# A change to a kernel

A Trainium2 kernel in raw Bass. Each change is traced through the code before it is run; then its result is given, and at the end why.

## The inputs

The reference program's inputs, by name, type and shape:

~~~text
x: float32 [4, 256, 256]
cond_2048: float32 [4, 256]
L0_cond_W_emb: float32 [256, 512]
L0_cond_b_emb: float32 [512]
L0_cond_g_norm: float32 [256]
L0_cond_W_qkv: float32 [256, 768]
L0_cond_g_q: float32 [16]
L0_cond_g_k: float32 [16]
L0_cond_W_out: float32 [256, 256]
L0_attn_W_qkv: float32 [256, 768]
L0_attn_W_out: float32 [256, 256]
L0_attn_b_out: float32 [256]
L0_ffn_w_gate: float32 [256, 1024]
L0_ffn_w_up: float32 [256, 1024]
L0_ffn_w_down: float32 [1024, 256]
L1_cond_W_ih: float32 [256, 768]
L1_cond_W_hh: float32 [256, 768]
L1_cond_b_ih: float32 [768]
L1_cond_b_hh: float32 [768]
L1_attn_w_qkv: float32 [256, 768]
L1_attn_w_o: float32 [256, 256]
L1_cond2_rms_weight: float32 [256]
L1_cond2_Wk: float32 [256, 256]
L1_cond2_Wo: float32 [256, 256]
L1_cond2_ln_gamma: float32 [256]
L1_cond2_ln_beta: float32 [256]
L1_ffn_Wr: float32 [256, 1]
L1_ffn_br: float32 [1]
L1_ffn_W1: float32 [256, 1024]
L1_ffn_b1: float32 [1024]
L1_ffn_W2: float32 [1024, 256]
L1_ffn_b2: float32 [256]
~~~

## The kernel

This version passes the check below. Parts that the changes do not touch are left out, as marked.

~~~python
from contextlib import ExitStack
import numpy as np
import concourse.bass as bass
from concourse import mybir
ALU = mybir.AluOpType
ACT = mybir.ActivationFunctionType
AX = mybir.AxisListType
F32 = mybir.dt.float32
BF16 = mybir.dt.bfloat16
I32 = mybir.dt.int32
P = 128
B, S, D = 4, 256, 256
NH, HD = 16, 16
KC = D // P
ST = S // P
TOK = B * S
NT = TOK // P
FF = 1024
FC = FF // P
HC = NH * 32 // P
NBLK = 8
# ... lines 22 to 29 left out
C_BASE = C_PART + KC
C_ROT = C_BASE + NT
C_ALL = C_ROT + ST * 2 * 2 * HD
# ... lines 33 to 52 left out
def build(nc, d, out):
    ctx = ExitStack()
    with ctx:
        def sb(name, shape, dt=F32):
            return ctx.enter_context(nc.sbuf_tensor(name, shape, dt))
        def psum(name, shape=(P, 512), dt=F32):
            return ctx.enter_context(nc.psum_tensor(name, list(shape), dt))
        def sem(name):
            return ctx.enter_context(nc.semaphore(name))
        cst = sb("cst", [P, C_ALL])
# ... lines 63 to 66 left out
        w_out2 = sb("w_out2", [P, KC, D])
        w_gate = sb("w_gate", [P, KC, FF])
# ... lines 69 to 75 stand in the diff
        up_flat = w_qkv1[:, :, :].rearrange("p k n -> p (k n)")
        w_up = [up_flat[:, 512 * n:512 * (n + 1)] for n in range(3)] + [w_out1[:, :, :].rearrange("p k n -> p (k n)")]
        w_out3 = sb("w_out3", [P, KC, D])
# ... lines 79 to 87 left out
        xT = sb("xT", [P, KC, TOK])
# ... lines 89 to 91 left out
        big_flat = big[:, :, :].rearrange("p a b -> p (a b)")
        g_tok = [big_flat[:, 4096 + 512 * k:4608 + 512 * k] for k in range(2)]
# ... lines 94 to 100 stand in the diff
        work = sb("work", [P, 6144])
        npair = work[:, 4096:5248]
        g_row = [a.rearrange("p (u g n) -> p u g n", u=32, g=2) for a in (big_flat[:, 0:4096], grids[:, :])]
        def part(at, *shape):
            n = int(np.prod(shape))
# ... lines 106 to 112 stand in the diff
        ssq = sb("ssq", [P, ST, 2 * NH])
        nrm = sb("nrm", [P, ST, 2 * NH])
        rq = sb("rq", [P, ST, 2 * NH])
        half = sb("half", [P, ST * 2 * NH])
        tmp = part(1024, ST, 2 * D)
        qkp = sb("qkp", [P, ST, 2 * NH, 32])
        qT = sb("qT", [P, HC, S])
# ... lines 120 to 127 stand in the diff
        sums = sb("sums", [P, NT])
        rstd = sb("rstd", [P, NT])
        adaA = sb("adaA", [P, KC, B])
        adaB = sb("adaB", [P, KC, B])
# ... lines 132 to 138 stand in the diff
        gmax = sb("gmax", [P, 3])
# ... lines 140 to 142 left out
        ident16 = sb("ident16", [P, P], BF16)
# ... lines 144 to 151 left out
        vs = [v_sb, work[:, 2048:3072].rearrange("p (t h e) -> p t h e", t=ST, e=VW)]
        kTs = [shared[:, 1024 * n:1024 * (n + 1)].rearrange("p (g s) -> p g s", g=HC) for n in range(2)]
        qTs = [qT, shared[:, 2048:3072].rearrange("p (g s) -> p g s", g=HC)]
        qRs = [shared[:, 3072 + S * n:3072 + S * (n + 1)] for n in range(2)]
# ... lines 156 to 161 stand in the diff
        later16 = sb("later16", [P, P], BF16)
        ix = grid
        ix1 = grid
        hid, sgm, kept = (work[:, FF * n:FF * (n + 1)] for n in range(3))
# ... lines 166 to 178 left out
        ld_x = sem("ld_x")
        ld_c = sem("ld_c")
        ld_w1 = sem("ld_w1")
        ld_g = sem("ld_g")
        rd_pe, rd_act, rd_dve, rd_pool = sem("rd_pe"), sem("rd_act"), sem("rd_dve"), sem("rd_pool")
        dve_step, act_step, pool_step = sem("dve_step"), sem("act_step"), sem("pool_step")
# ... lines 185 to 200 stand in the diff
            "const inv y yv e ev qk v8 t tc split proj x").split())
        (e_grid, e_gm, e_xg, e_xgc, e_gate, e_up, e_gc, e_uc, e_hid, e_kept0, e_kept1, e_tr, e_trc, e_dn, e_x2, p_step, gm_step) = (sem("e_" + n) for n in (
# ... lines 203 to 209 stand in the diff
            "wtc ks kr aexp yT rs8 fxc wexp gelu pe dve").split())
        in_order = (("wt", 2), ("x3", 4), ("keys", 1), ("srow", 1), ("attb", 1), ("proj", 1), ("y", 4), ("lb", 1), ("wrow", 1), ("fx", 1), ("selT", 1),
                    ("h1", 2), ("twc", 1), ("ol", 1), ("sc", 4))
        before = {n: sum(c for _, c in in_order[:k]) for k, (n, _) in enumerate(in_order)}
# ... lines 214 to 219 left out
        brT = sb("brT", [P, KC, B * NBLK])
# ... lines 221 to 246 left out
        def next_round(eng, n):
            for s in (rd_pe, rd_act, rd_dve, rd_pool):
                eng.wait_ge(s, n)
        def end_round(eng, last, n, rd):
            eng.wait_ge(last, n)
            eng.sem_inc(rd, 1)
# ... lines 253 to 392 stand in the diff
            def done(self, ins):
                self.n += 1
                ins.then_inc(self.s, 1)
                self.eng.wait_ge(self.s, self.n0 + self.n)
        def phase1_pe(pe):
            def qk_in(b, t):
                for k in range(KC):
                    mm = nc.tensor.matmul((pX, pY)[t][:, :], xnT[:, k, b * S + t * P:b * S + (t + 1) * P], w_qkv1[:, k, 0:2 * D],
                                          start=(k == 0), stop=(k == KC - 1), skip_group_check=True)
                mm.then_inc(a_qkv, 1)
            def v_in(b):
                for t in range(ST):
                    for k in range(KC):
                        mm = nc.tensor.matmul(pR[:, t * D:(t + 1) * D], xnT[:, k, b * S + t * P:b * S + (t + 1) * P], w_qkv1[:, k, 2 * D:3 * D],
                                              start=(k == 0), stop=(k == KC - 1), skip_group_check=True)
                mm.then_inc(a_qkv, 1)
            def heads_in(b, side, half):
# ... lines 410 to 420 left out
                for c in range(2):
                    for t in range(ST):
                        h0 = side * NH + 4 * (2 * half + c)
# ... lines 424 to 426 left out
            def scores(b, g):
                G = 4 * b + g
# ... lines 429 to 443 left out
            def rows_again(b, g):
                G = 4 * b + g
# ... lines 446 to 460 left out
            def by_key(b, g):
                G = 4 * b + g
# ... lines 463 to 490 left out
            def out_cols(b):
                pe.wait_ge(a_on, b + 1)
                for c in range(KC):
                    for t in range(ST):
                        mm = nc.tensor.transpose(pR[:, c * S + t * P:c * S + (t + 1) * P], o_sb[:, t, c * P:(c + 1) * P], ident)
                mm.then_inc(a_ot, 1)
# ... lines 497 to 595 left out
            def qk_out(b, t):
                act.wait_ge(a_qkv, 3 * b + t + 1)
                if b and t == 0:
                    act.wait_ge(a_qkn, 2 * b)
                nc.scalar.copy(tmp[:, t, :], (pX, pY)[t][:, :]).then_inc(a_qkvc, 1)
            def v_out(b):
                act.wait_ge(a_qkv, 3 * b + 3)
                nc.scalar.copy(vs[b % 2][:, :, :, 0:HD], pR[:, :].rearrange("p (t h e) -> p t h e", t=ST, e=HD)).then_inc(a_qkvc, 1)
            def out_of_groups(b, n):
                act.wait_ge(a_v, 4 * b + 2 * n + 2)
                nc.scalar.copy(oq[:, 2 * n:2 * n + 2, :].rearrange("p g s -> p (g s)"), pO[:, :]).then_inc(a_oqc, 1)
            def out_cols_out(b):
                act.wait_ge(a_ot, 3 * b + 3)
                nc.scalar.copy(oT[:, :, :].rearrange("p a b -> p (a b)"), pR[:, :]).then_inc(a_otc, 1)
# ... lines 610 to 702 left out
        def phase1_dve(v, n0):
# ... lines 704 to 711 left out
            def heads_out(b):
                v.wait_ge(a_t, 4 * b + 1)
                nc.vector.tensor_scalar(qTs[b % 2][:, 0:2, :].rearrange("p a b -> p (a b)"), pX[:, :], g_col[:, 0:1], None, ALU.mult).then_inc(a_t0c, 1)
                v.wait_ge(a_t, 4 * b + 2)
                nc.vector.tensor_copy(kTs[b % 2][:, 0:2, :].rearrange("p a b -> p (a b)"), pY[:, :]).then_inc(a_t0c, 1)
# ... lines 717 to 752 left out
            for b in range(B):
                for g in range(4):
                    G = 4 * b + g
# ... lines 756 to 795 left out
        def phase2_pe(pe):
# ... lines 797 to 831 left out
            def by_key(H):
                b, h = divmod(H, NH)
                g, j = divmod(h, 4)
                G = H // 4
# ... lines 836 to 869 left out
            def out_cols(b):
                pe.wait_ge(a_on, B + 2 * b + 2)
                for c in range(KC):
                    for t in range(ST):
                        mm = nc.tensor.transpose(pX[:, c * S + t * P:c * S + (t + 1) * P], o_sb[:, t, c * P:(c + 1) * P], ident)
                mm.then_inc(a_ot, 1)
# ... lines 876 to 932 left out
            def heads_out(b, side):
                act.wait_ge(p_t, 2 * b + side + 1)
                nc.scalar.copy((qT16s, kT16s)[side][b % 2].rearrange("p g s -> p (g s)"), pX.bitcast(BF16)).then_inc(p_tc, 1)
            def out_of_groups(b, n):
                act.wait_ge(a_v, Q + 4 * b + 2 * n + 2)
                if n == 0 and b:
                    act.wait_ge(a_ot, 3 * B + 3 * (b - 1) + 2)
                nc.scalar.copy(oq[:, 2 * n:2 * n + 2, :].rearrange("p g s -> p (g s)"), pR[:, :]).then_inc(a_oqc, 1)
# ... lines 941 to 944 left out
            def out_cols_out(b):
                act.wait_ge(a_ot, 3 * B + 3 * b + 3)
                nc.scalar.copy(oT[:, :, :].rearrange("p a b -> p (a b)"), pX[:, :]).then_inc(a_otc, 1)
# ... lines 948 to 985 left out
        def exps(b, q0, q1):
            return e16s[b % 2].rearrange("p (t n) -> p t n", t=ST)[:, :, D * q0:D * q1]
        def phase2_pool(pool):
# ... lines 989 to 1009 left out
            def split(G):
# ... lines 1011 to 1037 left out
            pool.wait_ge(p_qk, B)
            for a in g_row:
# ... lines 1040 to 1046 stand in the diff
            def exponents(b, q0, q1, done):
                e, y = exps(b, q0, q1), of_batch(b, q0, q1)
                if b >= 2:
                    v.wait_ge((p_qk, p_v8)[q0 == 2], b - 1)
                chain.done(nc.vector.tensor_scalar(e.bitcast(I32), y.bitcast(I32), EXP_BITS, None, ALU.bitwise_and))
                return nc.vector.tensor_scalar(e, e, 2.0 ** -6, 1.5 * 2.0 ** 20, ALU.max, ALU.mult).then_inc(done, 1)
            def top(H):
# ... lines 1054 to 1057 left out
                nc.vector.tensor_reduce(nraw[:, :, h], bank[H % 3].rearrange("p (t k) -> p t k", t=ST), AX.X, ALU.max, negate=True).then_inc(a_max, 1)
            def rows_out(G):
                v.wait_ge(a_r, Q + G + 1)
                if G >= 2:
                    v.wait_ge(a_k, Q + 4 * G - 4)
                nc.vector.tensor_copy(qR16s[G % 2], pY.bitcast(BF16)[:, 0:S]).then_inc(a_re, 1)
            def out_normalised(b, t):
# ... lines 1065 to 1071 left out
            def projected_out(b):
# ... lines 1073 to 1368 left out
        def pruned_pool(pool, chain, tile, n):
# ... lines 1370 to 1386 left out
            for e in range(4):
# ... lines 1388 to 1394 stand in the diff
                nc.gpsimd.memset(a[:, :], 0.0).then_inc(g_row0, 1)
# ... lines 1396 to 1398 left out
            for tile in range(TILES):
                if tile + 2 < TILES:
                    for n in range(2):
                        multiplied(pool, nc.gpsimd, chain, tile + 2, n)
# ... lines 1403 to 1413 stand in the diff
                for c in range(KC):
                    a = nc.gpsimd.tensor_copy(hist[:, tile, c, :, :], src[:, c])
# ... lines 1416 to 1422 stand in the diff
                v.wait_ge(e_dn, 2 * tile + m + 1)
                nc.vector.tensor_tensor(of_tile(xT[:, m, :], tile), by_token((bank_b, bank_d)[m][:, 0:P]),
                                        of_tile(xT[:, m, :], tile), ALU.add).then_inc(e_x2, 1)
            def rows_out(tile, n):
                if n == 0:
                    v.wait_ge(g_gi, tile + 1)
                return nc.vector.tensor_tensor(g_tok[tile % 2][:, P * n:P * (n + 1)], bank_a[:, P * n:P * (n + 1)],
                                               bias_rz[:, P * n:P * (n + 1)], ALU.add).then_inc(g_gd, 1)
            def keep_h(t):
                h = every(h_ring[:, h_at(t):h_at(t) + 24], 2, 3)
                return nc.vector.tensor_tensor(nzh[:, :].rearrange("p (x e) -> p x e", e=3)[:, :, 1:3], h.unsqueeze(2).broadcast_to([P, 8, 2]),
                                               signs[:, :].unsqueeze(1).broadcast_to([P, 8, 2]), ALU.mult).then_inc(g_zh, 1)
# ... lines 1435 to 1484 left out
                    keep_h(t + 1)
# ... lines 1486 to 1570 stand in the diff
            for bank, w in ((pM[0], wk), (pM[1], wo)):
# ... lines 1572 to 1576 left out
            tiles = lambda src: [(n, t, c, src[:, c, (2 * n + t) * P:(2 * n + t + 1) * P]) for n in range(4) for t in range(2) for c in range(KC)]
# ... lines 1578 to 1635 left out
            for t in range(NT):
                mm = nc.tensor.matmul(banks[t // 2][:, (t % 2) * D:(t % 2 + 1) * D], selT[:, t, :], xw[:, :], start=True, stop=True,
                                      skip_group_check=True)
# ... lines 1639 to 1766 left out
        def _(sp):
# ... lines 1768 to 1802 left out
            for k in range(KC):
                for n in range(2):
                    sp.dma_start(w_up[2 * k + n], d["L0_ffn_w_up"][k * P:(k + 1) * P, n * 512:(n + 1) * 512]).then_inc(ld_ud, 16)
            sp.dma_start(w_hh[:, :, :, :].rearrange("p k g n -> p k (g n)"), rows(d["L1_cond_W_hh"])).then_inc(ld_hh, 16)
            sp.wait_ge(e_xg, B)
            sp.dma_start(wk, rows(d["L1_cond2_Wk"])).then_inc(ld_f, 16)
            sp.dma_start(wo, rows(d["L1_cond2_Wo"])).then_inc(ld_f, 16)
            sp.wait_ge(g_row0, 2)
            for tile in range(TILES):
                sp.wait_ge(g_gd, 4 * tile + 4)
# ... lines 1813 to 1815 left out
            sp.wait_ge(e_gate, 2 * TILES)
# ... lines 1817 to 1823 stand in the diff
                sp.wait_ge(f_dve, from_dve("out", n + 1))
                sp.dma_start(o_d[:, 2 * n:2 * n + 2, :], lx[:, 2 * n:2 * n + 2, :]).then_inc(s_out, 16)
            sp.wait_ge(s_out, 16 * 4)
        @block.tensor
        def _(pe):
# ... lines 1829 to 1837 left out
            for n in range(8):
                src, c, hf = (x_tok, xr_tok)[n // 4], n // 2 % 2, n % 2
# ... lines 1840 to 1945 left out
~~~

## The check

Each version is built for the chip and then run in the instruction-level simulator with its race detector on. The run must end, and the outputs must be finite and agree with the reference within bounds. A version can fail by a data race, a semaphore race, a deadlock, NaN or inf, wrong values, a read of memory that it has not written, or a refusal by the build. The simulator fills memory that was never written with NaN and refuses most reads of bytes that still belong to an earlier tile.

## Change 1, to the kernel above

~~~diff
--- before.py
+++ after.py
@@ -69,7 +69,6 @@
         shared = sb("shared", [P, 4 * HC * S])
         w_kt = shared[:, 0:KC * FF].rearrange("p (c n) -> p c n", c=KC)
         w_down = shared[:, KC * FF:].rearrange("p (c n) -> p c n", c=FC)
-        kz = [shared[:, j * HC * S:(j + 1) * HC * S].rearrange("p (c n) -> p c n", c=HC) for j in range(4)]
         w_ih = sb("w_ih", [P, KC, 3 * D])
         w_hh = w_qkv2[:, :, :].rearrange("p k (g n) -> p k g n", g=3)
         w_qkv3 = w_qkv1
@@ -94,7 +93,6 @@
         xnT = sb("xnT", [P, KC, TOK])
         RING, TILE, TILES, G2_DMAS = 64, 32, S // 32, 16
         xn_flat = xnT[:, :, :].rearrange("p c n -> p (c n)")
-        hist = xn_flat.rearrange("p (t c b u) -> p t c b u", t=TILES, c=KC, b=B)
         xg = xn_flat.rearrange("p (t c n) -> p t c n", t=TILES, c=KC)
         grids = sb("grids", [P, 4 * B * S])
         grid, x0, wt0, wt1 = (grids[:, B * S * n:B * S * (n + 1)].rearrange("p (b s) -> p b s", b=B) for n in range(4))
@@ -106,7 +104,6 @@
             names = "abc"[:len(shape)]
             lhs = " ".join(names)
             return work[:, at:at + n].rearrange(f"p ({lhs}) -> p {lhs}", **dict(zip(names, shape)))
-        aT = sb("aT", [P, KC, S])
         oT = sb("oT", [P, KC, S])
         yT = sb("yT", [P, KC, S])
         sq = part(0, ST, 2 * D)
@@ -120,8 +117,9 @@
         VW = 32
         v_sb = sb("v_sb", [P, ST, NH, VW])
         probs_b = sb("probs_b", [P, 4, 512])
+        hist_flat = probs_b[:, :, :].rearrange("p a b -> p (a b)")
+        hist = hist_flat.rearrange("p (c b t u) -> p t c b u", t=TILES, c=KC, b=B)
         prob = [work[:, 3072 + 512 * k:3584 + 512 * k] for k in range(4)] + [probs_b[:, k, :] for k in range(4)]
-        by_q = prob[5:8]
         oq = part(5120, NH // 4, S)
         rinv = sb("rinv", [P, ST, NH])
         o_sb = sb("o_sb", [P, ST, D])
@@ -132,7 +130,6 @@
         banks8 = psum("banks8", (P, 8 * 512))
         bank = [banks8[:, 512 * k:512 * (k + 1)] for k in range(8)]
         pS, pT, pO, pM = bank[0:2], bank[2:4], bank[4], bank[5:8]
-        pSQ, pSK, pOV = pM, pS, (pT[1], pO)
         ident = cst[:, C_ID:C_ID + P]
         amax = sb("amax", [P, B * ST, 3])
         amax3 = sb("amax3", [P, 3])
@@ -156,6 +153,16 @@
         quads = [work[:, 3072:5120], probs_b[:, :, :].rearrange("p a b -> p (a b)")]
         quad_s = banks8[:, 0:2048]
         pR, pX, pY = pM
+        big_end = big_flat[:, 5120:6144]
+        c_qkp = [qkp, shared[:, 0:KC * FF].rearrange("p (t h e) -> p t h e", t=ST, e=32)]
+        c_vs = [v_sb, big_end.rearrange("p (t h e) -> p t h e", t=ST, e=VW)]
+        c_kT = [grids[:, 1024 * n:1024 * (n + 1)].rearrange("p (g s) -> p g s", g=HC) for n in range(2)]
+        c_qT = [qT, grids[:, 2048:3072].rearrange("p (g s) -> p g s", g=HC)]
+        c_qR = [grids[:, 3072 + S * n:3072 + S * (n + 1)] for n in range(2)]
+        c_p = [work[:, 1536 * n:1536 * (n + 1)].rearrange("p (j x) -> p j x", j=4) for n in range(2)]
+        raw = part(3072, ST, 2 * D)
+        turned = part(4096, ST, 2 * D)
+        quad_c = quad_s.rearrange("p (j x) -> p j x", j=4)
         zero8 = sb("zero8", [P, ST, 4])
         nraw = sb("nraw", [P, ST, NH])
         zero16 = sb("zero16", [P, 512], BF16)
@@ -185,16 +192,13 @@
         zero_ok = sem("zero_ok")
         s_sums, s_rstd, s_xr, s_ada, s_adat = sem("s_sums"), sem("s_rstd"), sem("s_xr"), sem("s_ada"), sem("s_adat")
         s_xt, s_xtc = sem("s_xt"), sem("s_xtc")
-        s_vcp, s_ms, s_qkn = (sem(n) for n in ("s_vcp", "s_ms", "s_qkn"))
+        s_ms = sem("s_ms")
         (a_s, a_max, a_r, a_re, a_k, a_exp, a_v, a_oqc, a_ot, a_on, a_otc, a_qkv, a_qkvc, a_sq, a_ms, a_qkn, a_t, a_t0c, a_tq1c, a_tk1c,
          a_q2, a_q2x, a_q2c, a_w, a_wotc, a_wpc, a_root, a_rq) = (sem("a_" + n) for n in (
             "s max r re k exp v oqc ot on otc qkv qkvc sq ms qkn t t0c tq1c tk1c q2 q2x q2c w wotc wpc root rq").split())
-        s_qkt, s_qktc_a, s_qktc_d = sem("s_qkt"), sem("s_qktc_a"), sem("s_qktc_d")
-        s_score, s_max, s_exp, s_pv, s_ova, s_ovb, s_ovt = (sem(n) for n in ("s_score", "s_max", "s_exp", "s_pv", "s_ova", "s_ovb", "s_ovt"))
-        s_o, s_ot, s_otc, s_proj = (sem(n) for n in ("s_o", "s_ot", "s_otc", "s_proj"))
+        (c_s, c_m, c_r, c_re, c_k, c_e, c_v, c_oqc, c_ot, c_on, c_otc, c_pj, c_x, c_qkv, c_qc, c_vc, c_rot, c_t, c_tc, c_td) = (sem("c_" + n) for n in (
+            "s m r re k e v oqc ot on otc pj x qkv qc vc rot t tc td").split())
         s_out = sem("s_out")
-        s_ptr, s_ptc = sem("s_ptr"), sem("s_ptc")
-        s_rinv = sem("s_rinv")
         ld_b, ld_ud, ld_w2 = sem("ld_b"), sem("ld_ud"), sem("ld_w2")
         s_am, s_gmax = sem("s_am"), sem("s_gmax")
         (p_const, p_inv, p_y, p_yv, p_e, p_ev, p_qk, p_v8, p_t, p_tc, p_split, p_proj, p_x) = (sem("p_" + n) for n in (
@@ -203,7 +207,6 @@
             "grid gm xg xgc gate up gc uc hid kept0 kept1 tr trc dn x2 pstep gmstep").split())
         e_kept = (e_kept0, e_kept1)
         ld_hh, ld_w3, ld_f, g_zero, g_zero5 = sem("ld_hh"), sem("ld_w3"), sem("ld_f"), sem("g_zero"), sem("g_zero5")
-        s_stage3, s_qkv3 = sem("s_stage3"), sem("s_qkv3")
         g_h, g_hist, g_rm, g_nm, g_zm, g_tr, g_tn, g_tz, g_sr, g_sz, g_th, g_pn, g_zh, g_gi, g_ni, g_gd, g_nd, g_act, g_g2, g_sdr, g_sdn, g_sdz, g_open, g_row0 = (sem("g_" + n) for n in (
             "h hist rm nm zm tr tn tz sr sz th pn zh gi ni gd nd act g2 sdr sdn sdz open row0").split())
         (f_wtc, f_ks, f_kr, f_aexp, f_yT, f_rs8, f_fxc, f_wexp, f_gelu, f_pe, f_dve) = (sem("f_" + n) for n in (
@@ -253,140 +256,8 @@
         def keep_warm(n, bank):
             for _ in range(n):
                 nc.tensor.matmul(bank[:, :], zero16[:, 0:P], zero16[:, :], start=True, stop=True, skip_group_check=True)
-        def attn_pe(pe, i, ahead):
-            n0, w0 = i * NH, i * NH
-            def scores(h):
-                if h < 4:
-                    pe.wait_ge(s_qktc_d, i * 5 + (h + 2))
-                if h == 8:
-                    pe.wait_ge(s_qktc_a, i * 2 + 2)
-                c, k = h // 4, kz[h % 4]
-                for t in range(ST):
-                    tile, o = slice(t * P, (t + 1) * P), t * S
-                    n = P * (t + 1)
-                    nc.tensor.matmul(pSQ[h % 3][:, o:o + n], qT[:, c, tile], k[:, c, 0:n], start=True, stop=False, skip_group_check=True)
-                    mm = nc.tensor.matmul(pSQ[h % 3][:, o + t * P:o + (t + 1) * P], ident16[:, :], later16[:, :], start=False, stop=True, skip_group_check=True)
-                mm.then_inc(s_score, 1)
-            def turn(h):
-                pe.wait_ge(s_exp, n0 + (h + 1))
-                if h == 0:
-                    pe.wait_ge(s_qktc_a, i * 2 + 1)
-                if h >= 2:
-                    pe.wait_ge(s_ptc, w0 + (h - 1))
-                for kt in range(ST):
-                    for qt in range(kt, ST):
-                        o = kt * S + (qt - kt) * P
-                        mm = nc.tensor.transpose(pSK[h % 2][:, o:o + P], by_q[h % 3][:, qt * S + kt * P:qt * S + (kt + 1) * P], ident)
-                mm.then_inc(s_ptr, 1)
-            def values(g):
-                pe.wait_ge(s_ptc, w0 + (4 * g + 4))
-                for kt in range(ST):
-                    q0 = kt * P
-                    for j in range(4):
-                        h = 4 * g + j
-                        mm = nc.tensor.matmul(pOV[g // 2][32 * j:32 * j + 32, (g % 2) * S + q0:(g % 2 + 1) * S], v_sb[:, kt, h, :],
-                                              prob[h % 5][:, kt * S:(kt + 1) * S - q0], start=(kt == 0), stop=(kt == ST - 1),
-                                              skip_group_check=True)
-                mm.then_inc(s_pv, 1)
-            for h in range(NH + 3):
-                if h >= 3:
-                    turn(h - 3)
-                if h < NH:
-                    scores(h)
-                if h >= 8 and h % 4 == 0:
-                    values(h // 4 - 2)
-            ahead(0)
-            values(NH // 4 - 1)
-            ahead(1)
-            for n in range(2):
-                pe.wait_ge((s_ova, s_ovb)[n], i + 1)
-                for g in (2 * n, 2 * n + 1):
-                    for t in range(ST):
-                        mm = nc.tensor.transpose(pSK[t][:, g * P:(g + 1) * P], oq[:, g, t * P:(t + 1) * P], ident)
-            mm.then_inc(s_ovt, 1)
-        def attn_act(act, i):
-            n0, g0, w0 = i * NH, i * (NH // 4), i * NH
-            for h in range(NH):
-                act.wait_ge(s_max, n0 + (h + 1))
-                if h >= 3:
-                    act.wait_ge(s_ptr, w0 + (h - 2))
-                for t in range(ST):
-                    o, n = t * S, P * (t + 1)
-                    a = nc.scalar.activation(by_q[h % 3][:, o:o + n], pSQ[h % 3][:, o:o + n], ACT.Exp, bias=nraw[:, t, h:h + 1])
-                a.then_inc(s_exp, 1)
-            act.wait_ge(s_pv, g0 + 4)
-            nc.scalar.copy(oq[:, 2:4, :].rearrange("p g s -> p (g s)"), pOV[1][:, :]).then_inc(s_ovb, 1)
-        def attn_dve(v, i, meanwhile):
-            n0, g0, w0 = i * NH, i * (NH // 4), i * NH
-            def top(h):
-                v.wait_ge(s_score, n0 + (h + 1))
-                for t in range(ST):
-                    m = nc.vector.tensor_reduce(nraw[:, t, h:h + 1], pSQ[h % 3][:, t * S:t * S + P * (t + 1)], AX.X, ALU.max, negate=True)
-                m.then_inc(s_max, 1)
-            for h in range(NH + 3):
-                if h >= 3:
-                    e = h - 3
-                    v.wait_ge(s_ptr, w0 + (e + 1))
-                    if e >= 5:
-                        v.wait_ge(s_pv, g0 + ((e - 5) // 4 + 1))
-                    nc.vector.tensor_copy(prob[e % 5][:, 0:3 * P], pSK[e % 2][:, 0:3 * P]).then_inc(s_ptc, 1)
-                if h < NH:
-                    top(h)
-            v.wait_ge(s_pv, g0 + 2)
-            nc.vector.tensor_copy(oq[:, 0:2, :].rearrange("p g s -> p (g s)"), pOV[0][:, :]).then_inc(s_ova, 1)
-            meanwhile()
-            v.wait_ge(s_ovt, i + 1)
-            by_head = [b[:, :].rearrange("p (h e) -> p h e", e=32) for b in pSK]
-            for t in range(ST):
-                a = nc.vector.reciprocal(rinv[:, t, :], by_head[t][:, :, HD])
-            a.then_inc(s_rinv, 1)
-            v.wait_ge(s_rinv, i + 1)
-            for t in range(ST):
-                a = nc.vector.tensor_tensor(o_sb[:, t, :].rearrange("p (h e) -> p h e", e=HD), by_head[t][:, :, 0:HD],
-                                            bcast_heads(rinv[:, t, :]), ALU.mult)
-            a.then_inc(s_o, 1)
         def bcast_heads(a):
             return a.unsqueeze(2).broadcast_to([P, a.shape[1], HD])
-        def head_rows(pe, i):
-            pe.wait_ge(s_qkn, i * 2 + 2)
-            for n in (0, 2, 1, 3):
-                for c in range(2):
-                    for t in range(ST):
-                        h0 = (n // 2) * NH + (n % 2) * 8 + 4 * c
-                        mm = nc.tensor.transpose((pS, pT)[n // 2][n % 2][:, c * S + t * P:c * S + (t + 1) * P],
-                                                 qkp[:, t, h0:h0 + 4, :].rearrange("p h e -> p (h e)"), ident)
-                mm.then_inc(s_qkt, 1)
-            keep_warm(6, pO)
-        def head_rows_copy(v, i):
-            v.wait_ge(s_qkt, i * 4 + 1)
-            nc.vector.tensor_copy(qT[:, 0:2, :].rearrange("p a b -> p (a b)"), pS[0][:, :]).then_inc(s_qktc_d, 1)
-            v.wait_ge(s_qkt, i * 4 + 2)
-            for j in range(4):
-                k_rows(nc.vector.tensor_copy, 0, j).then_inc(s_qktc_d, 1)
-        def head_rows_copy_act(act, i):
-            act.wait_ge(s_qkt, i * 4 + 3)
-            nc.scalar.copy(qT[:, 2:4, :].rearrange("p a b -> p (a b)"), pS[1][:, :]).then_inc(s_qktc_a, 1)
-            act.wait_ge(s_qkt, i * 4 + 4)
-            for j in range(4):
-                a = k_rows(nc.scalar.copy, 1, j)
-            a.then_inc(s_qktc_a, 1)
-        def k_rows(copy, n, j):
-            q = slice(32 * j, 32 * j + 32)
-            return copy(kz[j][q, 2 * n:2 * n + 2, :].rearrange("p a b -> p (a b)"), pT[n][q, :])
-        def out_proj(pe, i, w):
-            keep_warm(5, pT[0])
-            pe.wait_ge(s_o, i + 1)
-            for c in range(KC):
-                for t in range(ST):
-                    mm = nc.tensor.transpose(pT[0][:, c * S + t * P:c * S + (t + 1) * P], o_sb[:, t, c * P:(c + 1) * P], ident)
-            mm.then_inc(s_ot, 1)
-            keep_warm(3, pT[1])
-            pe.wait_ge(s_otc, i + 1)
-            for m in range(KC):
-                for k in range(KC):
-                    mm = nc.tensor.matmul(pT[1][:, m * S:(m + 1) * S], w[:, k, m * P:(m + 1) * P], oT[:, k, :],
-                                          start=(k == 0), stop=(k == KC - 1), skip_group_check=True)
-            mm.then_inc(s_proj, 1)
         class Chain:
             def __init__(self, eng, s, n0=0):
                 self.eng, self.s, self.n0, self.n = eng, s, n0, 0
@@ -1040,7 +911,7 @@
                 nc.gpsimd.memset(a[:, :, :, :], 0.0).then_inc(g_row0, 1)
             pool.wait_ge(p_split, 4 * B)
             pool.sem_inc(rd_pool, 4)
-            phase3_pool(pool)
+            phase3_pool(pool, ch.n0 + ch.n)
         def phase2_dve(v, n1):
             chain = Chain(v, dve_step, n1)
             v.wait_ge(e_gm, B)
@@ -1388,7 +1259,7 @@
                 a = op.tensor_scalar(k4[:, :, e:e + 1], w[:, :, e:e + 1], float(2 - e), None, ALU.is_ge)
             chain.done(a)
             op.tensor_tensor(k, k, h, ALU.mult).then_inc(e_kept[n], 1)
-        def phase3_pool(pool):
+        def phase3_pool(pool, n2):
             chain = Chain(pool, p_step)
             pool.wait_ge(e_xg, B)
             for a in (h_ring, gate_r, pre_n):
@@ -1403,11 +1274,13 @@
                         pruned_pool(pool, chain, tile + 2, n)
                 if tile == TILES - 1:
                     pool.wait_ge(e_dn, 2 * TILES)
-                    nc.gpsimd.memset(shared[:, :], 0.0).then_inc(g_zero5, 1)
-                    nc.gpsimd.memset(qkp[:, :, :, :], 0.0).then_inc(g_zero5, 1)
-                    pool.wait_ge(g_zero5, 2)
-                    nc.gpsimd.memset(qkp[:, :, NH:2 * NH, HD], 1.0).then_inc(g_zero5, 1)
+                    for a in c_qkp:
+                        nc.gpsimd.memset(a[:, :, :, :], 0.0).then_inc(g_zero5, 1)
+                    nc.gpsimd.memset(big_end, 1.0).then_inc(g_zero5, 1)
                     pool.wait_ge(g_zero5, 3)
+                    for a in c_qkp:
+                        nc.gpsimd.memset(a[:, :, NH:2 * NH, HD], 1.0).then_inc(g_zero5, 1)
+                    pool.wait_ge(g_zero5, 5)
                 pool.wait_ge(g_h, TILE * (tile + 1) + 1)
                 at = h_at(TILE * tile + 1)
                 src = h_ring[:, at:at + 24 * TILE].rearrange("p (u b c e) -> p c b u e", b=B, c=KC, e=3)[:, :, :, :, 2]
@@ -1416,7 +1289,7 @@
                 a.then_inc(g_hist, 1)
             pool.wait_ge(g_hist, TILES)
             pool.sem_inc(rd_pool, 5)
-            phase5_pool(pool)
+            phase5_pool(pool, n2)
         def phase3_dve(v, n2):
             chain = Chain(v, dve_step, n2)
             def grown(tile, m):
@@ -1486,85 +1359,331 @@
             v.wait_ge(g_h, S + 1)
             v.sem_inc(rd_dve, 5)
             phase5_dve(v, chain.n0 + chain.n)
+        AT = (slice(0, P), slice(P, 3 * P))
+        def rope(op, b, t, x, done):
+            rot = cst[:, C_ROT + t * 4 * HD:C_ROT + (t + 1) * 4 * HD].rearrange("p (n f) -> p n f", n=2)
+            table = lambda lo, hi: rot[:, :, lo:hi].unsqueeze(2).broadcast_to([P, 2, NH, hi - lo])
+            heads = lambda a: a.rearrange("p (n h e) -> p n h e", n=2, e=HD)
+            x, y, z = heads(x), heads(turned[:, 0, :]), heads(turned[:, 1, :])
+            op.tensor_tensor(z[:, :, :, 0:HD // 2], x[:, :, :, HD // 2:HD], table(HD, HD + HD // 2), ALU.mult)
+            op.tensor_tensor(z[:, :, :, HD // 2:HD], x[:, :, :, 0:HD // 2], table(HD + HD // 2, 2 * HD), ALU.mult)
+            done(op.tensor_tensor(y, x, table(0, HD), ALU.mult))
+            return op.tensor_tensor(c_qkp[b % 2][:, t, :, 0:HD], turned[:, 0, :].rearrange("p (h e) -> p h e", e=HD),
+                                    turned[:, 1, :].rearrange("p (h e) -> p h e", e=HD), ALU.add).then_inc(c_rot, 1)
         def phase5_pe(pe):
-            def project(n, t):
-                if t == 0:
-                    pe.wait_ge(s_stage3, n)
-                for o, w0, w1 in ((pM[t][:, :], 0, 2 * D), (pM[2][:, t * D:(t + 1) * D], 2 * D, 3 * D)):
+            def tokens(b, t, k):
+                return hist_flat[:, k * TOK + b * S + t * P:k * TOK + b * S + (t + 1) * P]
+            def qk_in(b, t):
+                if b >= 2:
+                    pe.wait_ge(c_tc, 4 * b - 3 + t)
+                for k in range(KC):
+                    mm = nc.tensor.matmul((pX, pY)[t][:, :], tokens(b, t, k), w_qkv3[:, k, 0:2 * D], start=(k == 0), stop=(k == KC - 1), skip_group_check=True)
+                mm.then_inc(c_qkv, 1)
+            def v_in(b):
+                if b >= 2:
+                    pe.wait_ge(c_on, 2 * b - 2)
+                elif b:
+                    pe.wait_ge(c_qc, 2)
+                for t in range(ST):
                     for k in range(KC):
-                        mm = nc.tensor.matmul(o, aT[:, k, t * P:(t + 1) * P], w_qkv3[:, k, w0:w1],
+                        mm = nc.tensor.matmul((pY if b else pO)[:, t * D:(t + 1) * D], tokens(b, t, k), w_qkv3[:, k, 2 * D:3 * D],
                                               start=(k == 0), stop=(k == KC - 1), skip_group_check=True)
-                mm.then_inc(s_qkv3, 1)
+                mm.then_inc(c_qkv, 1)
+            def head_tile(out, b, side, half, t):
+                for c in range(2):
+                    h0 = side * NH + 4 * (2 * half + c)
+                    mm = nc.tensor.transpose(out[:, c * S + t * P:c * S + (t + 1) * P], c_qkp[b % 2][:, t, h0:h0 + 4, :].rearrange("p h e -> p (h e)"), ident)
+                return mm
+            def heads_in(b, side, half):
+                if half == 0 and side == 0:
+                    pe.wait_ge(c_rot, 2 * b + 2)
+                    if b >= 2:
+                        pe.wait_ge(c_otc, b - 1)
+                    else:
+                        pe.wait_ge(c_qc, 1)
+                elif half == 0:
+                    pe.wait_ge(c_vc, b + 1)
+                elif side == 0:
+                    if b >= 2:
+                        pe.wait_ge(c_x, b - 1)
+                    else:
+                        pe.wait_ge(c_tc, 3)
+                else:
+                    pe.wait_ge(c_tc, 4 * b)
+                for t in range(ST):
+                    mm = head_tile((pX, pY)[side], b, side, half, t)
+                mm.then_inc(c_t, 1)
+            def scores(G):
+                b, g = divmod(G, 4)
+                if b == 0:
+                    pe.wait_ge(c_td, 1 + g // 2)
+                    pe.wait_ge(c_tc, 1 + g // 2)
+                else:
+                    pe.wait_ge(c_tc, 4 * b + 2 * (g // 2))
+                if G:
+                    pe.wait_ge(c_e, G)
+                for t in range(ST):
+                    for j in range(4):
+                        r = slice(32 * j, 32 * j + 32)
+                        nc.tensor.matmul(bank[j][:, AT[t]], c_qT[b % 2][r, g, t * P:(t + 1) * P], c_kT[b % 2][r, g, 0:P * (t + 1)],
+                                         start=True, stop=False, skip_group_check=True)
+                for t in range(ST):
+                    for j in range(4):
+                        mm = nc.tensor.matmul(bank[j][:, AT[t].stop - P:AT[t].stop], ident16[:, :], later16[:, :], start=False, stop=True, skip_group_check=True)
+                mm.then_inc(c_s, 1)
+            def rows_again(G):
+                b, g = divmod(G, 4)
+                if G:
+                    pe.wait_ge(c_re, G)
+                else:
+                    pe.wait_ge(c_td, 2)
+                for n, t in enumerate((1, 0)):
+                    pe.wait_ge(c_m, 2 * G + n + 1)
+                    mm = nc.tensor.transpose(pR[:, t * P:(t + 1) * P], c_qkp[b % 2][:, t, 4 * g:4 * g + 4, :].rearrange("p h e -> p (h e)"), ident)
+                mm.then_inc(c_r, 1)
+            def by_key(G):
+                b, g = divmod(G, 4)
+                for t in range(ST):
+                    for j in range(4):
+                        nc.tensor.matmul(bank[j][:, AT[t].stop - P:AT[t].stop], later16[:, :], ident16[:, :], start=True, stop=False, skip_group_check=True)
+                pe.wait_ge(c_re, G + 1)
+                for t in range(ST):
+                    for k in range(t + 1):
+                        for j in range(4):
+                            r = slice(32 * j, 32 * j + 32)
+                            o = AT[t].start + k * P
+                            mm = nc.tensor.matmul(bank[j][:, o:o + P], c_kT[b % 2][r, g, k * P:(k + 1) * P], c_qR[G % 2][r, t * P:(t + 1) * P],
+                                                  start=(k != t), stop=True, skip_group_check=True)
+                mm.then_inc(c_k, 1)
+            def values(G):
+                b, g = divmod(G, 4)
+                pe.wait_ge(c_e, G + 1)
+                if g == 0:
+                    pe.wait_ge(c_vc, b + 1)
+                if g % 2 == 0 and G:
+                    pe.wait_ge(c_oqc, G // 2)
+                if G == 0:
+                    pe.wait_ge(c_tc, 2)
+                for k in range(ST):
+                    for j in range(4):
+                        o = (g % 2) * S
+                        mm = nc.tensor.matmul(pO[32 * j:32 * j + 32, o + k * P:o + S], c_vs[b % 2][:, k, 4 * g + j, :],
+                                              c_p[G % 2][:, j, k * S:S + k * P], start=(k == 0), stop=(k == ST - 1), skip_group_check=True)
+                mm.then_inc(c_v, 1)
+            def out_rows(b, t):
+                pe.wait_ge(c_oqc, 2 * b + 2)
+                if b + 2 < B:
+                    pe.wait_ge(c_qc, 2 * b + 3 + t)
+                elif b + 1 < B:
+                    pe.wait_ge(c_tc, 4 * b + 5 + t)
+                else:
+                    pe.wait_ge(c_x, b)
+                for g in range(4):
+                    mm = nc.tensor.transpose((pX, pY)[t][:, g * P:(g + 1) * P], oq[:, g, t * P:(t + 1) * P], ident)
+                mm.then_inc(c_ot, 1)
+            def out_cols(b):
+                pe.wait_ge(c_on, 2 * b + 2)
+                for c in range(KC):
+                    for t in range(ST):
+                        mm = nc.tensor.transpose((pX if b + 1 < B else pR)[:, c * S + t * P:c * S + (t + 1) * P], o_sb[:, t, c * P:(c + 1) * P], ident)
+                mm.then_inc(c_ot, 1)
+            def projected(b):
+                pe.wait_ge(c_otc, b + 1)
+                if b + 2 < B:
+                    pe.wait_ge(c_tc, 4 * b + 7)
+                for m in range(KC):
+                    for k in range(KC):
+                        mm = nc.tensor.matmul(pX[:, m * S:(m + 1) * S], w_out3[:, k, m * P:(m + 1) * P], oT[:, k, :],
+                                              start=(k == 0), stop=(k == KC - 1), skip_group_check=True)
+                mm.then_inc(c_pj, 1)
             next_round(pe, 14)
             pe.wait_ge(ld_w3, 16)
             for t in range(ST):
-                project(1, t)
-            with pe.Fori(0, B) as i:
-                keep_warm(6, pT[0])
-                pe.wait_ge(rd_act, i + 14)
-                pe.wait_ge(rd_dve, i + 14)
-                head_rows(pe, i)
-                pe.wait_ge(s_vcp, i + 1)
-                attn_pe(pe, i, ahead=lambda t: project(i + 2, t))
-                out_proj(pe, i, w_out3)
-                end_round(pe, s_proj, i + 1, rd_pe)
+                qk_in(0, t)
+            v_in(0)
+            keep_warm(10, bank[0])
+            pe.wait_ge(c_vc, 1)
+            for t in range(ST):
+                pe.wait_ge(c_rot, t + 1)
+                if t:
+                    head_tile(pX, 0, 0, 0, 0)
+                    head_tile(pX, 0, 0, 0, 1).then_inc(c_t, 1)
+                    head_tile(pY, 0, 1, 0, 0)
+                    head_tile(pY, 0, 1, 0, 1).then_inc(c_t, 1)
+                    head_tile(pR, 0, 0, 1, 1).then_inc(c_t, 1)
+                    head_tile(pO, 0, 1, 1, 1).then_inc(c_t, 1)
+                else:
+                    head_tile(pR, 0, 0, 1, 0)
+                    head_tile(pO, 0, 1, 1, 0)
+                    keep_warm(6, bank[0])
+            keep_warm(3, bank[0])
+            for G in range(4 * B):
+                b, g = divmod(G, 4)
+                scores(G)
+                if g == 0 and b:
+                    heads_in(b, 0, 1)
+                    heads_in(b, 1, 1)
+                if g == 1 and b + 1 < B:
+                    qk_in(b + 1, 1)
+                if g == 2 and b:
+                    out_rows(b - 1, 1)
+                if g == 3 and b + 1 < B:
+                    heads_in(b + 1, 0, 0)
+                    heads_in(b + 1, 1, 0)
+                if G:
+                    values(G - 1)
+                rows_again(G)
+                by_key(G)
+                if g == 0 and b + 1 < B:
+                    qk_in(b + 1, 0)
+                if g == 1 and b:
+                    out_rows(b - 1, 0)
+                if g == 2 and b + 1 < B:
+                    v_in(b + 1)
+                if g == 2 and b:
+                    out_cols(b - 1)
+                if g == 3 and b:
+                    projected(b - 1)
+            keep_warm(3, bank[0])
+            values(4 * B - 1)
+            keep_warm(3, bank[0])
+            for t in range(ST):
+                out_rows(B - 1, t)
+            keep_warm(4, bank[0])
+            out_cols(B - 1)
+            keep_warm(3, bank[0])
+            projected(B - 1)
+            pe.wait_ge(c_pj, B)
+            pe.sem_inc(rd_pe, 4)
             phase6_pe(pe)
         def phase5_act(act):
+            def qk_out(b, t):
+                act.wait_ge(c_qkv, 3 * b + t + 1)
+                if b >= 2:
+                    act.wait_ge(c_rot, 2 * b + t - 1)
+                nc.scalar.copy(raw[:, t, :], (pX, pY)[t][:, :]).then_inc(c_qc, 1)
+            def v_out(b):
+                act.wait_ge(c_qkv, 3 * b + 3)
+                if b >= 2:
+                    act.wait_ge(c_v, 4 * b - 4)
+                nc.scalar.copy(c_vs[b % 2][:, :, :, 0:HD], (pY if b else pO)[:, :].rearrange("p (t h e) -> p t h e", t=ST, e=HD)).then_inc(c_vc, 1)
+            def heads_out(b, side, half, src):
+                act.wait_ge(c_t, 4 * b + 2 * half + side + 1)
+                if b >= 2 and half == 0:
+                    act.wait_ge(c_k, 4 * b - 4)
+                nc.scalar.copy((c_qT, c_kT)[side][b % 2][:, 2 * half:2 * half + 2, :].rearrange("p g s -> p (g s)"), src[:, :]).then_inc(c_tc, 1)
+            def out_of_groups(b, n):
+                act.wait_ge(c_v, 4 * b + 2 * n + 2)
+                if n == 0 and b:
+                    act.wait_ge(c_ot, 3 * b - 1)
+                nc.scalar.copy(oq[:, 2 * n:2 * n + 2, :].rearrange("p g s -> p (g s)"), pO[:, :]).then_inc(c_oqc, 1)
+            def out_cols_out(b):
+                act.wait_ge(c_ot, 3 * b + 3)
+                if b:
+                    act.wait_ge(c_pj, b)
+                nc.scalar.copy(oT[:, :, :].rearrange("p a b -> p (a b)"), (pX if b + 1 < B else pR)[:, :]).then_inc(c_otc, 1)
+            def exps(G):
+                act.wait_ge(c_k, G + 1)
+                if G >= 2:
+                    act.wait_ge(c_v, G - 1)
+                nc.scalar.activation(c_p[G % 2], quad_c[:, :, 0:3 * P], ACT.Exp).then_inc(c_e, 1)
             next_round(act, 14)
-            with act.Fori(0, B) as i:
-                act.wait_ge(s_qkv3, i * 2 + 2)
-                nc.scalar.copy(v_sb[:, :, :, 0:HD], pM[2][:, :].rearrange("p (t h e) -> p t h e", t=ST, e=HD)).then_inc(s_vcp, 1)
-                head_rows_copy_act(act, i)
-                attn_act(act, i)
-                act.wait_ge(s_ot, i + 1)
-                nc.scalar.copy(oT[:, :, :].rearrange("p a b -> p (a b)"), pT[0][:, :]).then_inc(s_otc, 1)
-                end_round(act, s_otc, i + 1, rd_act)
+            v_out(0)
+            for half in range(2):
+                heads_out(0, 1, half, (pY, pO)[half])
+            for G in range(4 * B):
+                b, g = divmod(G, 4)
+                if g == 0 and b:
+                    heads_out(b, 0, 1, pX)
+                    heads_out(b, 1, 1, pY)
+                if g == 1 and b + 1 < B:
+                    qk_out(b + 1, 1)
+                if g == 3 and b + 1 < B:
+                    heads_out(b + 1, 0, 0, pX)
+                    heads_out(b + 1, 1, 0, pY)
+                if g == 0 and b:
+                    out_of_groups(b - 1, 1)
+                if g == 2:
+                    out_of_groups(b, 0)
+                exps(G)
+                if g == 0 and b + 1 < B:
+                    qk_out(b + 1, 0)
+                if g == 2 and b + 1 < B:
+                    v_out(b + 1)
+                if g == 2 and b:
+                    out_cols_out(b - 1)
+            out_of_groups(B - 1, 1)
+            out_cols_out(B - 1)
+            act.wait_ge(c_otc, B)
+            act.sem_inc(rd_act, 4)
             phase6_act(act)
-        def phase5_pool(pool):
+        def phase5_pool(pool, n2):
+            ch = Chain(pool, pool_step, n2)
             next_round(pool, 14)
-            def staged(b):
-                for c in range(KC):
-                    a = nc.gpsimd.tensor_copy(aT[:, c, :].rearrange("p (t o u) -> p t o u", t=TILES, o=1), hist[:, :, c, b, :])
-                a.then_inc(s_stage3, 1)
-            staged(slice(0, 1))
-            with pool.Fori(0, B) as i:
-                nxt = pool.snap((i + 1) % B)
-                pool.wait_ge(s_qkv3, i * 2 + 2)
-                staged(bass.ds(nxt, 1))
-                end_round(pool, s_stage3, i + 2, rd_pool)
+            for b in range(1, B):
+                if b >= 2:
+                    pool.wait_ge(c_r, 4 * b - 4)
+                    ch.done(nc.gpsimd.memset(c_qkp[b % 2][:, :, 0:NH, HD], 0.0))
+                for t in range(ST):
+                    pool.wait_ge(c_qc, 2 * b - 1 + t)
+                    pool.wait_ge(c_rot, 2 * b + t)
+                    rope(nc.gpsimd, b, t, raw[:, t, :], ch.done)
+            pool.wait_ge(c_rot, 2 * B)
+            pool.sem_inc(rd_pool, 4)
             phase6_pool(pool)
         def phase5_dve(v, n3):
-            heads = lambda a: a.rearrange("p (n h e) -> p n h e", n=2, e=HD)
-            def rotate(ch, n, tiles):
-                if 0 in tiles:
-                    ch.done(nc.vector.memset(qkp[:, :, 0:NH, HD], 0.0))
-                for t in tiles:
-                    v.wait_ge(s_qkv3, n * 2 + (t - 1))
-                    rot = cst[:, C_ROT + t * 4 * HD:C_ROT + (t + 1) * 4 * HD].rearrange("p (n f) -> p n f", n=2)
-                    table = lambda lo, hi: rot[:, :, lo:hi].unsqueeze(2).broadcast_to([P, 2, NH, hi - lo])
-                    src, a, b = heads(pM[t][:, :]), heads(tmp[:, t, :]), heads(sq[:, t, :])
-                    nc.vector.tensor_tensor(a, src, table(0, HD), ALU.mult)
-                    nc.vector.tensor_tensor(b[:, :, :, 0:HD // 2], src[:, :, :, HD // 2:HD], table(HD, HD + HD // 2), ALU.mult)
-                    ch.done(nc.vector.tensor_tensor(b[:, :, :, HD // 2:HD], src[:, :, :, 0:HD // 2], table(HD + HD // 2, 2 * HD), ALU.mult))
-                    nc.vector.tensor_tensor(qkp[:, t, :, 0:HD], tmp[:, t, :].rearrange("p (h e) -> p h e", e=HD),
-                                            sq[:, t, :].rearrange("p (h e) -> p h e", e=HD), ALU.add).then_inc(s_qkn, 1)
+            chain = Chain(v, dve_step, n3)
+            def top(G):
+                b, g = divmod(G, 4)
+                v.wait_ge(c_s, G + 1)
+                for t in (1, 0):
+                    nc.vector.tensor_reduce(c_qkp[b % 2][:, t, 4 * g:4 * g + 4, HD], quad_c[:, :, AT[t]], AX.X, ALU.max, negate=True).then_inc(c_m, 1)
+            def rows_out(G):
+                v.wait_ge(c_r, G + 1)
+                if G >= 2:
+                    v.wait_ge(c_k, G - 1)
+                nc.vector.tensor_copy(c_qR[G % 2][:, :], pR[:, 0:S]).then_inc(c_re, 1)
+            def out_normalised(b, t):
+                v.wait_ge(c_ot, 3 * b + t + 1)
+                x = (pX, pY)[t][:, :].rearrange("p (h e) -> p h e", e=32)
+                chain.done(nc.vector.reciprocal(rinv[:, t, :], x[:, :, HD]))
+                if b and t == 0:
+                    v.wait_ge(c_ot, 3 * b)
+                nc.vector.tensor_tensor(o_sb[:, t, :].rearrange("p (h e) -> p h e", e=HD), x[:, :, 0:HD], bcast_heads(rinv[:, t, :]), ALU.mult).then_inc(c_on, 1)
+            def projected_out(b):
+                v.wait_ge(c_pj, b + 1)
+                nc.vector.tensor_tensor(xT[:, :, b * S:(b + 1) * S], pX[:, :].rearrange("p (c s) -> p c s", c=KC), xT[:, :, b * S:(b + 1) * S], ALU.add).then_inc(c_x, 1)
+            def block_sums(b):
+                v.wait_ge(c_x, b + 1)
+                chain.done(nc.vector.tensor_reduce(brT[:, :, b * NBLK:(b + 1) * NBLK], xT[:, :, b * S:(b + 1) * S].rearrange("p c (n s) -> p c n s", n=NBLK), AX.X, ALU.add))
             next_round(v, 14)
-            chain = Chain(v, dve_step, n3)
-            rotate(chain, 1, (0, 1))
-            with v.Fori(0, B) as i:
-                N = 5
-                ch = Chain(v, dve_step, i * N + chain.n0 + chain.n)
-                head_rows_copy(v, i)
-                attn_dve(v, i, meanwhile=lambda: rotate(ch, i + 2, (0,)))
-                rotate(ch, i + 2, (1,))
-                v.wait_ge(s_proj, i + 1)
-                ch.done(nc.vector.tensor_tensor(xT[:, :, bass.ds(i * S, S)], pT[1][:, :].rearrange("p (c s) -> p c s", c=KC),
-                                                xT[:, :, bass.ds(i * S, S)], ALU.add))
-                ch.done(nc.vector.tensor_reduce(brT[:, :, bass.ds(i * NBLK, NBLK)], xT[:, :, bass.ds(i * S, S)].rearrange("p c (n s) -> p c n s", n=NBLK),
-                                                AX.X, ALU.add))
-                v.sem_inc(rd_dve, 1)
-                assert ch.n == N, ch.n
-            phase6_dve(v, chain.n0 + chain.n + B * N)
+            for t in range(ST):
+                v.wait_ge(c_qkv, t + 1)
+                if t:
+                    v.wait_ge(c_rot, t)
+                rope(nc.vector, 0, t, (pX, pY)[t][:, :], chain.done)
+            for half in range(2):
+                v.wait_ge(c_t, 2 * half + 1)
+                nc.vector.tensor_copy(c_qT[0][:, 2 * half:2 * half + 2, :].rearrange("p g s -> p (g s)"), (pX, pR)[half][:, :]).then_inc(c_td, 1)
+            for G in range(4 * B):
+                b, g = divmod(G, 4)
+                top(G)
+                rows_out(G)
+                if g == 0 and b >= 2:
+                    block_sums(b - 2)
+                if g == 2 and b:
+                    out_normalised(b - 1, 1)
+                if g == 1 and b:
+                    out_normalised(b - 1, 0)
+                if g == 3 and b:
+                    projected_out(b - 1)
+            block_sums(B - 2)
+            for t in range(ST):
+                out_normalised(B - 1, t)
+            projected_out(B - 1)
+            block_sums(B - 1)
+            v.sem_inc(rd_dve, 4)
+            phase6_dve(v, chain.n0 + chain.n)
         def phase6_pe(pe):
             next_round(pe, 18)
             pe.wait_ge(ld_f, 16 * LD_F)
@@ -1817,7 +1936,7 @@
             sp.wait_ge(e_up, 2 * TILES)
             sp.dma_start(w_1[:, :, :], rows(d["L1_ffn_W1"])).then_inc(ld_f, 16)
             sp.dma_start(w_qkv3[:, :, :], rows(d["L1_attn_w_qkv"])).then_inc(ld_w3, 16)
-            next_round(sp, 18)
+            sp.wait_ge(e_dn, 2 * TILES)
             sp.dma_start(w_2[:, :, :], rows(d["L1_ffn_W2"])).then_inc(ld_w2, 16)
             o_d = out.rearrange("b (t p) d -> p (b t) d", p=P)
             for n in range(4):
~~~

### Trace

1. The diff, in order.
- `kz`, the old `hist` over `xn_flat`, `aT`, `by_q`, `pSQ/pSK/pOV` go.
- `hist` becomes a view of `probs_b`, order (c b t u).
- New views: `c_qkp` (qkp, shared 0:2048), `c_vs` (v_sb, big_flat 5120:6144), `c_kT/c_qT/c_qR` in grids and qT, `c_p` (work 0:3072), `raw` (3072:4096), `turned` (4096:5120), `quad_c` (banks 0-3).
- Old s_* semaphores are replaced by c_*.
- The old attention helpers are deleted.
- `phase3_pool` and `phase5_pool` take a chain count. The end memsets change, with g_zero5 reaching 5.
- Phase 5 is rewritten on PE, ACT, Pool and DVE, unrolled over G = 0..15.
- The W2 load waits on e_dn instead of round 18.

2. Space and views. `hist` needs 2*4*256 = 2048 columns and probs_b has 2048. Element (c,b,t,u) sits at c*1024+b*256+32t+u, which `tokens` reads as k*TOK+b*S+t*P. In work, c_p ends at 3072, raw at 4096, turned at 5120, and oq starts at 5120. In grids, kT takes 0:2048, qT 2048:3072, qR 3072:3584. Nothing overlaps.

3. Memsets. Two c_qkp clears and the big_end fill bring g_zero5 to 3. The two K-side ones columns follow `wait_ge(g_zero5, 3)` and bring 5, which is waited. Column HD is thus 0 for q and 1 for k. Columns 17:32 of big_end are 1, but only column HD of the output is used as a sum, and only 0:HD as values. Any other users of big_end in phase 3 would be in left-out lines, and the location of w_2 is in left-out lines.

4. Rope. For (b,t), qk_out raises c_qc to 2b-1+t, the value Pool waits for. Pool also waits c_rot 2b+t, so `turned` is free. Raw is rewritten at b=2,t=0 after c_rot 3, which is rope(1,0). At b=2 the HD memset waits c_r 4, meaning rows_again of G=0..3 has finished. DVE's two c_rot increments precede Pool's because Pool waits for 2.

5. Start of PE. v_in(0) fills pO, and pO is reused by transposes after c_vc 1. pX and pY are overwritten after c_rot 2. pR receives rows_again(0) after c_td 2, and values(0) touches pO after c_tc 2. These reuses close.

6. Middle trip, G=4..8. qk_in(2,0) waits c_tc 5 (pX copied). out_rows(0,0) waits c_oqc 2 and c_qc 3. out_rows(0,1) waits c_qc 4. v_in(2) waits c_on 2, which DVE gives after rows_out(6), and by_key(6) precedes v_in on PE, so there is no cycle. heads_in(2,0,0) waits c_otc 1. projected(0) waits c_tc 7 = heads_out(2,0,0). heads_in(2,0,1) waits c_x 1. heads_out(2,..) waits c_k 4, freeing qT/kT set 0.

7. Is the max column overwritten while a transpose still needs zero? top(4) writes heads 0..3 after scores(4); heads_in(1,0,1) reads heads 8..15. top(6), which writes heads 8..11, follows c_s 7, issued after those transposes. PE matmuls complete in program order, so the two do not meet.

8. Last trip. out_rows(3,t) waits c_x 3. out_cols(3) goes to pR, whose last reader gave c_re 16. projected(3) waits c_otc 4. The oT rewrite waits c_pj b, and the o_sb rewrite waits c_ot 3b. Each phase-5 engine adds 4 to its rd semaphore: 14 becomes 18, what `next_round(pe, 18)` wants. No deadlock or count error appears.

9. Layout of probabilities. by_key puts key tile 0 × query tile 0 in 0:128, key 0 × query 1 in 128:256, key 1 × query 1 in 256:384. values reads k=0 as 0:256 and k=1 as 256:384. The mask as stationary against the identity gives later16 transposed, the right orientation. Exp reads four banks at 384 columns each, which is the same extent.

10. Do the accumulation groups in one bank survive each other? In `scores`, for bank 0, t=0 is `start=True` on 0:128, then t=1 is `start=True` on 128:384, and the masks come afterwards with `start=False`. The Trainium skill's PSUM page states that a first matmul clears the written bits of the whole 2 KiB bank in the quadrants written, not merely its own columns. All outputs here have 128 partitions. So t=1 clears the bits of 0:128, and the t=0 mask overwrites the scores instead of adding. The maximum for t=0 becomes the mask's own maximum. Alone this only spoils the stabiliser, since any finite shift cancels in the normalisation.

11. The deleted code issued each tile's score and then its mask at once, before the next tile's start, so it did not have this interleaving.

12. The same question for `by_key`. The mask of t=0 opens 0:128 with `start=True`; the mask of t=1 opens 256:384 with `start=True` and clears the bank's bits. Then t=0,k=0 runs with `start=(k != t)` = False on 0:128: the bit is clear, so the score overwrites the mask. Next t=1,k=0 has start=True on 128:256 and clears the bits of 256:384. t=1,k=1 with start=False overwrites that mask too. Both diagonal blocks lose the causal mask in all four banks, for every G.

13. Effect. Exp then gives future keys within the diagonal tile full weight, and `values` sums them into numerator and denominator. The numbers stay ordinary in size, hence normally finite, but attention is no longer causal. `skip_group_check=True` is on all these matmuls, and the bits raise no error of their own.

14. Is the same damage present in `values` or `v_in`? In `values`, each j owns its quadrant: k=0 starts and k=1 adds within the same columns, with no other start there between. In `v_in` and `projected`, each column group finishes before the next opens. These are sound.

15. Weighing. Waits, rings and round counts close on the printed lines. What does not close is the order of starts in `by_key`, met on every schedule from G=0: finite but wrong attention outputs. The doubt left is whether the simulator's clear covers the bank as the chip's does; if it covers only the written columns, the masks survive and the version would pass. The forecast is wrong values.

Verdict before the run: it gives wrong values (chance of passing: 40 in 100).

### Result

The version failed with a data race.

~~~text
PsumBankConflict: PSUM bank conflict (core 0): Activation READ(banks8) and the earlier PE WRITE(banks8) both use PSUM bank 0, partitions 0-31, and nothing orders them: the earlier instruction is PE instruction #8879 and engine Activation is only synchronized with PE instructions through #8872.
Prior Instruction I-10851 :  PE Matmult out=[dt.float32@banks8_set:[[4096, 128], [1, 512]]] in=[dt.bfloat16@zero16_set:[[512, 128], [1, 512]], dt.bfloat16@zero16_set:[[512, 128], [1, 128]]] start_tensor_calc=True stop_tensor_calc=True tile_size=(128, 128) tile_position=(0, 0) 
Current Instruction I-14648 : ACT Activation wait:S[c_v]>=14 out=[dt.float32@work_set+1536:[[6144, 128], [1, 1536]]] in=[dt.float32@banks8_set:[[4096, 128], [512, 4], [1, 384]], 0, 1, 0] func=ActivationFunctionType.Exp  update:S[c_e]++1
~~~

## Trying a fix

The Activation line, waiting for `c_v` at 14, is `exps(15)` (`G - 1`); it reads columns 0:384 of banks 0 to 3. The PE line is a matmul of `zero16` into 512 columns at offset 0: the added `keep_warm(3, bank[0])` before `values(4 * B - 1)`. `exps(15)` knows PE only through `c_k` 16 from `by_key(15)`; PE waits for `c_e` 16 only inside `values(15)`, after that warm-up. So zeros can replace scores being read. Bank `pR` is free there: `by_key(15)` waited for `c_re` 16, and `out_cols(3)` comes later. The warm-ups after `values(15)` are covered, those before `scores(0)` precede all scores. The separate fault of steps 10 and 12 is mended too: each masked group must finish before another start in its bank.

~~~diff
--- before.py
+++ after.py
@@ -1428,5 +1428,4 @@
                         nc.tensor.matmul(bank[j][:, AT[t]], c_qT[b % 2][r, g, t * P:(t + 1) * P], c_kT[b % 2][r, g, 0:P * (t + 1)],
                                          start=True, stop=False, skip_group_check=True)
-                for t in range(ST):
                     for j in range(4):
                         mm = nc.tensor.matmul(bank[j][:, AT[t].stop - P:AT[t].stop], ident16[:, :], later16[:, :], start=False, stop=True, skip_group_check=True)
@@ -1444,10 +1443,10 @@
             def by_key(G):
                 b, g = divmod(G, 4)
-                for t in range(ST):
-                    for j in range(4):
-                        nc.tensor.matmul(bank[j][:, AT[t].stop - P:AT[t].stop], later16[:, :], ident16[:, :], start=True, stop=False, skip_group_check=True)
                 pe.wait_ge(c_re, G + 1)
                 for t in range(ST):
                     for k in range(t + 1):
+                        if k == t:
+                            for j in range(4):
+                                nc.tensor.matmul(bank[j][:, AT[t].stop - P:AT[t].stop], later16[:, :], ident16[:, :], start=True, stop=False, skip_group_check=True)
                         for j in range(4):
                             r = slice(32 * j, 32 * j + 32)
@@ -1545,5 +1544,5 @@
                 if g == 3 and b:
                     projected(b - 1)
-            keep_warm(3, bank[0])
+            keep_warm(3, pR)
             values(4 * B - 1)
             keep_warm(3, bank[0])
~~~

The warm-up now writes a bank whose last DVE read PE has already waited for, so bank 0 stays untouched until `c_e` 16. The masks and scores pair up without a start between them, which is right whether a start clears the whole bank or only its columns. Semaphore counts and space stay the same. The run had reached G=15, so little of phase 5 remains unseen; phase 6 and the earlier `w_2` load are the main doubt. Chance of passing: 83 in 100.

The patched version passed the check.

The run confirms that the patched version passes; it was not run on a chip. The patch cures the fault: the warm-up leaves the bank that `exps(15)` reads. No run tried the warm-up hunk without the two mask hunks, so the run does not prove their need. They keep the masking but give up an overlap: in `by_key` the masks now follow `pe.wait_ge(c_re, G + 1)`, where they could be issued ahead of it.

## Why change 1 failed

By the Trainium skill's PSUM page, a PE write and a ScalarE read in one bank and quadrant at once raise `PSUM_COLLISION`, and the reader mostly gets wrong data. Zeros landing before the read would also replace scores. A chip would be harmed in both cases; only zeros that land after the read do no harm, and no wait ensures that order. Before the change, the warm-ups in the attention loop went to `pT` and `pO`, while the scores that ACT read stood in `pM`.

The trace in hindsight. Step 8 went from the last trip straight to `out_rows(3,t)` and passed over `keep_warm(3, bank[0])`; step 15 then stated that the waits close, and that the version would pass if the masks survived, which the race rules out. No step checks a warm-up matmul. Setting that line beside `exps(15)`, and noting where PE waits for `c_e`, would have shown the open pair.

The fault of steps 10 to 13 stands by the skill page's zero region, which covers the whole bank. No run shows the values that it gives, since the failing run ended on the race. The patched version lacks it: `scores` masks each t before the next start, and `by_key` finishes each masked block before another start in its bank. Step 15 drew its forecast from that fault alone; the race had gone unseen.

To carry over. Treat each warm-up matmul as a PSUM write, here of a full bank, and find the wait that orders it after the last reader of that bank on another engine, especially after a loop's final trip. Where several groups share a bank, also trace every start over the whole bank in the quadrants that it writes.
